# A change to a kernel

A Trainium2 kernel in raw Bass. Each change is traced through the code before it is run; then its result is given, and at the end why.

## The inputs

From the reference program:

~~~python
kernel_name = 'mk_gnn_resnorm_d2_gnn_r32_97d25c'
~~~

The reference program's inputs, by name, type and shape:

~~~text
x: float32 [3125, 256]
src: int32 [50000]
dst: int32 [50000]
edge_weight: float32 [50000]
L0_gnn_W: float32 [512, 256]
L0_gnn_b: float32 [256]
L1_gnn_Wl0: float32 [256, 256]
L1_gnn_Wr0: float32 [256, 256]
L1_gnn_att0: float32 [8, 32]
L1_gnn_b0: float32 [256]
L1_gnn_Wl1: float32 [256, 256]
L1_gnn_Wr1: float32 [256, 256]
L1_gnn_att1: float32 [8, 32]
L1_gnn_b1: float32 [256]
~~~

## The kernel

This version passes the check below. Parts that the changes do not touch are left out, as marked.

~~~python
import concourse.bass as bass
from concourse import mybir
from contextlib import ExitStack
FP32 = mybir.dt.float32
BF16 = mybir.dt.bfloat16
I32 = mybir.dt.int32
ALU = mybir.AluOpType
ACT = mybir.ActivationFunctionType
AX = mybir.AxisListType.X
P = 128
N, D, H, E = 3125, 256, 8, 50000
C = D // H
# ... lines 13 to 16 left out
EB = NB + 1
EP = EB * P
G = 4
PAIRS = (NB + 2 * NT - 1) // 2
NI = -(-2 * PAIRS // G) * G
NG = NI // G
IR = NI // G
K = P // H
WG = K // G
NW = -(-NI // K)
RING = 3 * WG
# ... lines 28 to 34 stand in the diff
PW3 = 3 * D // 2
BIG = 1.0e30
NO_EDGE_DST = float(NP + 800)
# ... lines 38 to 43 left out
class Chain:
    def __init__(self, eng, sem, base=0):
        self.eng, self.sem, self.n = eng, sem, base
    def __call__(self, ins):
        self.n += 1
        ins.then_inc(self.sem, 1)
        self.eng.wait_ge(self.sem, self.n)
def build(nc, x, src, dst, edge_weight, W0, b0, gat, out):
    top = ExitStack()
    def sb(name, shape, dt):
        return top.enter_context(nc.sbuf_tensor(name, shape, dt))
    def dram(name, shape, dt):
        return nc.dram_tensor(name, shape, dt)
    def group_of(value, most):
        return nc.s_assert_within(value, 0, most, skip_runtime_bounds_check_because="visit v is at tile j(v) <= v, and groups + tiles - 1 visits leave v - j(v) < groups")
# ... lines 59 to 62 left out
    def tiles_of(eng, pair, count):
        return nc.values_load_multi_w_load_instructions(JP[0:1, bass.ds(pair, count)], (eng.engine,), min_val=0, max_val=NT - 1,
                                                        skip_runtime_bounds_check_because="a count of tile boundaries, of which there are most")[1]
    stage_no = [0]
    def stage():
        stage_no[0] += 1
        k = stage_no[0]
        ctx = ExitStack()
# ... lines 71 to 75 left out
        def sem(name):
            sems.append(nc.alloc_semaphore(name=f"s{k}_{name}"))
            return sems[-1]
        ps = lambda name, shape: ctx.enter_context(nc.psum_tensor(f"p{k}_{name}", shape, FP32))
        return ctx, sem, ps
    with top:
        src_d = dram("src_sorted", [EB, P], FP32)
        dst_d = dram("dst_sorted", [EB, P], FP32)
        prev_d = dram("prev_dst", [EB, P], FP32)
# ... lines 85 to 91 stand in the diff
        sup_d = dram("rows_by_src", [EP, UW], FP32)
        tab_d = dram("gather_table", [NP + 1, XW], FP32)
        line_d = dram("chunk_lines", [NW, LINE], FP32)
        iota_row = sb("iota_row", [P, P], FP32)
        iota_p = sb("iota_p", [P, 1], FP32)
        minus_p = sb("minus_p", [P, 1], FP32)
        ident = sb("ident", [P, P], FP32)
        ones = sb("ones", [P, P], FP32)
        step_no = sb("step_no", [P, G], FP32)
# ... lines 101 to 103 left out
        gath = sb("gath", [P, RING * G * RW], FP32)
        ROWS = gath[:, :].rearrange("p (i w) -> p i w", w=RW)
        node = sb("node", [P, NT * (RW + PW3)], FP32)
        ACC = node[:, 0:NT * RW].rearrange("p (t w) -> p t w", t=NT)
        PARTS3 = node[:, NT * RW:].bitcast(BF16).rearrange("p (t c w) -> p t c w", t=NT, c=3)
        XL = node[:, NT * (RW + PW3 - D):].rearrange("p (t w) -> p t w", t=NT)
        SUP = node[:, 0:NT * D].rearrange("p (t d) -> p t d", t=NT)
        WGT = node[:, NT * RW:NT * RW + NI]
        POSI = node[:, NT * RW + NI:NT * RW + 2 * NI].bitcast(I32)
# ... lines 113 to 121 stand in the diff
        HOTS = sb("HOTS", [P, 2, G * P], FP32)
        OHT = HOTS
        EDGE_HOTS = HOTS[:, :, :].rearrange("p s n -> p (s n)").bitcast(BF16).rearrange("p (s n) -> p s n", s=4)
        OH = sb("OH", [P, 2, G, P], FP32)
        work = sb("work", [P, 2 * G * D + 2 * G * (D + H)], FP32)
        T = work[:, 2 * G * D:].rearrange("p (s w) -> p s w", s=2)
# ... lines 128 to 137 left out
        ctx, sem, ps = stage()
        with ctx:
# ... lines 140 to 150 left out
            JUNK = tmp_w[:, 8 * EB:9 * EB]
            NX = tmp_w[:, 9 * EB:10 * EB]
            RESET = tmp_w[:, 0:NI]
            small = ctx.enter_context(nc.sbuf_tensor("prep_small", [P, 640], FP32))
            before, down, up = RST[:, 0, 0:P], RST[:, 1, 0:P], RST[:, 2, 0:P]
            RT = small[:, 8:8 + NT]
            CD = small[:, 40:40 + NT + NJ]
# ... lines 158 to 163 left out
            HALF2 = small[:, 288:288 + NJ].bitcast(I32)
            S2 = small[:, 320:320 + NJ]
            OFS = small[:, 352:352 + NJ]
            DOF = small[:, 384:384 + NJ]
# ... lines 168 to 175 stand in the diff
            LE = small[:, 552:552 + G]
            PAST = JUNK[:, 0:G * NJ].rearrange("p (g j) -> p g j", g=G)
            low_rst = RST[:, :, :].rearrange("p w e -> p (w e)")
            rows = [part[:, at + k * G * P:at + (k + 1) * G * P].rearrange("p (g q) -> p g q", g=G)[0:IR]
                    for part, at in ((gath, NT * EB), (low_rst, G * P)) for k in range(6)]
            W0B = WB[:, 0:2 * D]
# ... lines 182 to 188 stand in the diff
            psum_pos = ps("pos", [P, 512])
            psum_tr = [ps(f"tr{k}", [P, 512]) for k in range(4)]
            pad_set, x_loaded, dst_in, src_in, w_in = sem("pad_set"), sem("x_loaded"), sem("dst_in"), sem("src_in"), sem("w_in")
            consts, chain = sem("consts"), sem("chain")
# ... lines 193 to 198 left out
            visits_ready, visits_stored, visits_back = sem("visits_ready"), sem("visits_stored"), sem("visits_back")
            first_in, rows_in, rows_ready, pos_in, skips_ready = sem("first_in"), sem("rows_in"), sem("rows_ready"), sem("pos_in"), sem("skips_ready")
# ... lines 201 to 204 left out
            def load_edges(eng, tile, flat, done):
                eng.dma_start(tile[0:MANY, :], flat[0:MANY * EB].rearrange("(p c) -> p c", c=EB)).then_inc(done, 16)
                eng.dma_start(tile[MANY:P - 1, :], flat[MANY * EB:(P - 1) * EB].rearrange("(p c) -> p c", c=EB)).then_inc(done, 16)
                eng.dma_start(tile[P - 1:P, 0:LAST_EDGES], flat[(P - 1) * EB:E].rearrange("(a c) -> a c", a=1)).then_inc(done, 16)
            with nc.Block() as block:
                @block.sync
                def _(sp):
# ... lines 212 to 223 left out
                    sp.dma_start(sup_d[E:E + P, :], gath[:, 0:UW]).then_inc(zeros_stored, 16)
                    sp.dma_start(sup_d[E + P:EP, :], gath[0:EP - E - P, 0:UW]).then_inc(zeros_stored, 16)
# ... lines 226 to 229 left out
                    sp.dma_start(JP[0:1, :], step_d[:, 0:NI].rearrange("a (c two) -> a c two", two=2)[:, :, 0],
                                 allow_slow_non_contiguous=True).then_inc(steps_back, 16)
                    sp.wait_ge(pos_ready, 1)
                    sp.dma_start(whole(pos_d), POS).then_inc(pos_stored, 16)
# ... lines 234 to 244 stand in the diff
                    sp.wait_ge(first_in, 64)
                    sp.wait_ge(steps_back, 16)
                    sp.wait_ge(visits_back, 32)
                @block.gpsimd
                def _(pool):
                    IMP = dict(allow_small_or_imprecise_dtypes=True)
                    pool.memset(ident[:, :], 0.0).then_inc(consts, 1)
# ... lines 252 to 254 left out
                    pool.memset(ones[:, :], 1.0).then_inc(consts, 1)
                    pool.iota(tile_no[:, :], pattern=[[1, NT]], base=0, channel_multiplier=0, **IMP).then_inc(consts, 1)
                    pool.iota(iota_row[:, :], pattern=[[1, P]], base=0, channel_multiplier=0, **IMP).then_inc(consts, 1)
                    pool.iota(iota_p[:, :], pattern=[[0, 1]], base=0, channel_multiplier=1, **IMP).then_inc(consts, 1)
                    pool.iota(step_no[:, :], pattern=[[IR, G]], base=0, channel_multiplier=1, **IMP).then_inc(consts, 1)
# ... lines 260 to 281 left out
                def _(dve):
# ... lines 283 to 292 left out
                    for j in range(NJ):
                        link(dve.tensor_scalar(JUNK, DF, float(P * (j + 1)), 0.0, ALU.is_lt, ALU.add,
                                               accum_out=CD[:, NT + j:NT + j + 1]))
# ... lines 296 to 346 left out
                    for k in range(NT):
                        dve.scalar_tensor_tensor(CUMv[:, k, :], CUMv[:, k, :], OFF[:, k:k + 1], Mv[:, k, :], ALU.add, ALU.mult).then_inc(placed, 1)
                    dve.wait_ge(rows_in, 20 * 16)
# ... lines 350 to 360 left out
                    dve.tensor_scalar(RS, ST, -BIG, None, ALU.mult)
                    dve.scalar_tensor_tensor(PV2, LC, NOWHERE, VAL, ALU.add, ALU.mult)
                    link(dve.scalar_tensor_tensor(PS, PS, -float(NP), VAL, ALU.add, ALU.mult))
                    dve.tensor_scalar(PS, PS, float(NP), None, ALU.add)
# ... lines 365 to 384 stand in the diff
                def _(act):
                    act.wait_ge(pad_set, 2)
# ... lines 387 to 407 left out
                def _(pe):
                    def turn(t):
# ... lines 410 to 458 left out
        ctx, sem, ps = stage()
        with ctx:
# ... lines 461 to 475 left out
            hot_ready, exp_ready, u_ready, src_ready = sem("hot_ready"), sem("exp_ready"), sem("u_ready"), sem("src_ready")
# ... lines 477 to 492 left out
            with nc.Block() as block:
# ... lines 494 to 587 left out
                def _(pe):
# ... lines 589 to 596 left out
                    for q in range(NG):
# ... lines 598 to 603 left out
                        tiles = tiles_of(pe, 2 * q, 2)
# ... lines 605 to 633 left out
                def _(act):
                    for q in range(NG):
# ... lines 636 to 639 left out
                        for g in range(2):
                            i = G * q + g
                            ins = act.activation(U[:, q % 4, g, 0:D], expd[q % 2][:, g // 2, (g % 2) * D:(g % 2 + 1) * D], ACT.Copy,
                                                 scale=WGT[:, i:i + 1])
# ... lines 644 to 656 left out
                        if 10 <= q < 10 + BANKS:
# ... lines 658 to 660 left out
                            act.activation(RST[:, 4 * b:4 * b + n, 0:P], turn[b % 2][:, 0:n * P].rearrange("p (w e) -> p w e", e=P), ACT.Copy).then_inc(scan_ev, 1)
                        act.wait_ge(apart, q + 1)
                        if q >= 2:
                            act.wait_ge(edge_kept[q % 2], 16 * (q // 2))
                        act.activation(BY_EDGE[:, q % 2, :], APART, ACT.Relu, bias=ones[:, 0:1], scale=-1.0).then_inc(edge_hot, 1)
                @block.gpsimd
                def _(pool):
                    for q in range(NG):
                        pool.wait_ge(u_ready, q + 1)
                        pool.wait_ge(second_half, q + 1)
                        pool.nop(nofuse=True)
                        for g in range(G):
                            i = G * q + g
                            pool.indirect_dma_start(sup_d[:, :], bass.IndirectOffsetOnAxis(POSI[:, i:i + 1], 0), U[:, q % 4, g, :], None,
                                                    bounds_check=EP - 1, oob_is_err=False).then_inc(scattered[q % 4], 16)
                        pool.memset(SPARE[:, q:q + 1], 0.0)
                    for s in range(4):
# ... lines 678 to 741 stand in the diff
            act.activation(PARTS3[:, t, 0, :], rows, ACT.Copy).then_inc(first_of, 1)
        def remainder(eng, t, rows, first_of, last_of, rest_of):
            eng.wait_ge(first_of, t + 1)
            if t >= 4:
                eng.wait_ge(last_of, t - 3)
            eng.tensor_tensor(REST[:, t % 4, :], rows, PARTS3[:, t, 0, :], ALU.subtract).then_inc(rest_of, 1)
        def second_part(act, t, rest_of, second_of):
            act.wait_ge(rest_of, t + 1)
            act.activation(PARTS3[:, t, 1, :], REST[:, t % 4, :], ACT.Copy).then_inc(second_of, 1)
        def last_part(pool, t, second_of, last_of):
            pool.wait_ge(second_of, t + 1)
            pool.tensor_tensor(PARTS3[:, t, 2, :], REST[:, t % 4, :], PARTS3[:, t, 1, :], ALU.subtract).then_inc(last_of, 1)
        ctx, sem, ps = stage()
        with ctx:
# ... lines 756 to 769 left out
            chain, plus, moments, rooted, normed, stored = (
                sem("chain"), sem("plus"), sem("moments"), sem("rooted"), sem("normed"), sem("stored"))
            rows_copied, lin_copied, z_ready, weighted, self_ready = (
# ... lines 773 to 779 left out
            with nc.Block() as block:
                @block.sync
                def _(sp):
                    done = 0
                    for t in range(NT):
                        if done < PARTS and t == max(0, BORDER[done + 1] - 6):
                            sp.wait_ge(normed, done + 1)
                            sp.dma_start(x1_d[:, :].rearrange("(t p) d -> p t d", p=P)[:, span(done)], Xv[:, span(done)]).then_inc(stored, 16)
                            done += 1
                        sp.wait_ge(lin_copied, t + 1)
                        sp.dma_start(tab_d[P * t:P * t + P, :], LR[:, t % DEEP, 0, 0:XW]).then_inc(rows_stored[t % DEEP], 16)
                    sp.wait_ge(stored, 16 * PARTS)
                    for s in range(DEEP):
                        sp.wait_ge(rows_stored[s], 16 * len(range(s, NT, DEEP)))
                @block.gpsimd
                def _(pool):
                    CLEAR = {18: slice(0, 9), 20: slice(9, 17), 22: slice(17, NT)}
                    for t in range(NT):
                        pool.wait_ge(rows_copied, t + 1)
                        if t >= DEEP:
                            pool.wait_ge(self_ready, t - DEEP + 1)
                        pool.tensor_tensor(ZR[:, t % DEEP, :, 0:C], heads(LR[:, t % DEEP, 0, 0:D]), heads(LR[:, t % DEEP, 1, 0:D]),
                                           ALU.add).then_inc(z_ready, 1)
                        remainder(pool, t, LR[:, t % DEEP, 1, 0:D], first_of, last_of, rest_of)
                        if t:
                            last_part(pool, t - 1, second_of, last_of)
                        if t in CLEAR:
                            pool.wait_ge(plus, NT)
                            pool.memset(ACC[:, CLEAR[t]], 0.0)
                    last_part(pool, NT - 1, second_of, last_of)
                @block.scalar
                def _(act):
# ... lines 812 to 843 left out
                def _(pe):
                    def transpose(t):
                        if t in BORDER:
                            pe.wait_ge(normed, BORDER.index(t) + 1)
                        if t >= 2:
                            pe.wait_ge(flat_x, t - 1)
                        for k in range(2):
                            ins = pe.transpose(psum_x[t % 2][:, k * P:(k + 1) * P], Xv[:, t, k * P:(k + 1) * P], ident[:, :])
                        ins.then_inc(turned_x, 1)
# ... lines 853 to 867 left out
                def _(dve):
# ... lines 869 to 891 left out
                    def tile(t):
                        Zt = ZR[:, t % DEEP, :, 0:C]
                        dve.wait_ge(z_ready, t + 1)
                        dve.scalar_tensor_tensor(Zt, Zt, 0.0, heads(VEC[:, 2, :]), ALU.max, ALU.mult).then_inc(weighted, 1)
# ... lines 896 to 907 left out
        for layer, (_, _, _, bias) in enumerate(gat):
            ctx, sem, ps = stage()
            with ctx:
                expd = [ps(f"expd{k}", [P, 2, 512]) for k in range(2)]
# ... lines 912 to 918 stand in the diff
                LASTS, FIRSTS = rows[0:1, 0:KX], rows[0:1, KX:2 * KX]
                CARRIED, FACTOR, HANDED = rows[:, 2 * KX:2 * KX + 2], rows[:, 2 * KX + 2:2 * KX + 2 + H], rows[:, 2 * KX:2 * KX + 2 + H]
                def own_buf(name, shape):
                    return ctx.enter_context(nc.sbuf_tensor(f"{name}{layer}", shape, FP32))
                SC = own_buf("scores", [P, 2, H, K])
                FWD = own_buf("forward", [P, P + 1])
                BWD = own_buf("backward", [P, P + 1])
# ... lines 926 to 942 left out
                expanded, lin_ready, plus, weighted, scored = (
                    sem("expanded"), sem("lin_ready"), sem("plus"), sem("weighted"), sem("scored"))
                by_row, ends_ready, in_rows, carried, copied, grow_ready = (
# ... lines 946 to 959 stand in the diff
                def chunk_at(t, past):
                    for u in range(NW):
                        if WG * u + groups(u) - 1 + past == t:
                            return u
                    return None
# ... lines 965 to 970 stand in the diff
                def weigh(eng, q, g0, g1, by):
                    R = slots(q, g0, g1)[:, :, 0:D].rearrange("p g (h c) -> p g h c", h=H)
                    return eng.tensor_tensor(R, R, by.unsqueeze(3).broadcast_to([P, g1 - g0, H, C]), ALU.mult)
                with nc.Block() as block:
                    @block.sync
                    def _(sp):
# ... lines 977 to 980 left out
                        def of_edges(a):
                            if a >= 4:
                                sp.wait_ge(hots, a - 3)
                            sp.dma_start(EDGE_HOTS[:, a % 4, :], of_tile_d[a]).then_inc(edge_in[a % 4], 16)
                        def ahead(sp):
                            sp.dma_start(VEC[:, 0, :], bias.rearrange("(a n) -> a n", a=1).broadcast_to([P, D])).then_inc(next_in, 16)
# ... lines 987 to 1006 left out
                        sp.wait_ge(expanded, NG)
# ... lines 1008 to 1011 left out
                    def _(pool):
                        def gather(q):
                            if q >= RING:
                                pool.wait_ge(summed, 2 * (q - RING + 1))
                            pool.nop(nofuse=True)
                            for g in range(G):
                                i = G * q + g
                                pool.indirect_dma_start(ROWS[:, i % (RING * G), 0:XW], None, tab_d[:, :],
                                                        bass.IndirectOffsetOnAxis(SRCI[:, i:i + 1], 0)).then_inc(gathered[q % RING], 16)
                        for q in range(NG):
                            gather(q)
# ... lines 1023 to 1028 stand in the diff
                            tiles = tiles_of(pe, 2 * q, 2)
# ... lines 1030 to 1044 stand in the diff
                            if t + 1 < NG:
                                expand(t + 1)
                            u = chunk_at(t, 1)
                            if u is not None:
                                pe.wait_ge(ends_ready, u + 1)
# ... lines 1050 to 1058 stand in the diff
                                if a < END_OF_ROWS:
# ... lines 1060 to 1067 stand in the diff
                                        ins = pe.matmul(sums[k][:, 0:RW], OH[:, a % 2, g, :], slots(a, g, g + 1)[:, 0, :], start=(g % 2 == 0), stop=(g % 2 == 1))
                                    ins.then_inc(summed, 1)
                            if u is not None:
                                pe.wait_ge(copied, u + 1)
# ... lines 1072 to 1083 stand in the diff
                        Tv = T.rearrange("p s (g h c) -> p s g h c", g=G, h=H)
                        dve.memset(SC[:, :, :, :], -BIG)
                        dve.memset(FWD[:, :], -BIG)
                        dve.memset(rows[0:1, 0:2 * KX], -BIG)
                        dve.memset(line[:, :], -BIG).then_inc(set_up, 1)
                        def product(q):
# ... lines 1090 to 1105 stand in the diff
                            dve.wait_ge(lin_ready, q + 1)
                            dve.tensor_reduce(SC[:, q // WG % 2, :, k:k + G].rearrange("p h k -> p k h"), Tv[:, q % 2], AX, ALU.add).then_inc(scored, 1)
                        def ends(u):
                            dve.wait_ge(by_row, u + 1)
                            if u:
                                dve.wait_ge(final, u)
                            link(dve.tensor_tensor_scan(FWD[:, 1:P + 1], RST[:, u, 0:P], BY_ROW, -BIG, ALU.add, ALU.max))
                            dve.tensor_tensor_scan(BWD[:, ::-1], RST[:, u, :][:, ::-1], FWD[:, ::-1], -BIG, ALU.add, ALU.max).then_inc(ends_ready, 1)
# ... lines 1114 to 1131 left out
                        def shift(u):
                            n = G * groups(u)
                            TOP = FINAL.rearrange("p (h k) -> p k h", h=H)[:, 0:n, :]
                            dve.wait_ge(final, u + 1)
                            if u:
                                dve.wait_ge(exps, 2 * u)
                            dve.tensor_tensor(SHIFTED[:, 0:n, :], SC[:, u % 2, :, 0:n].rearrange("p h k -> p k h"), TOP, ALU.subtract).then_inc(shifted, 1)
                            dve.tensor_tensor(at_chunk(u, n)[:, :, XW:RW], TOP, END[:, K * u:K * u + n].unsqueeze(2).broadcast_to([P, n, H]),
                                              ALU.mult).then_inc(shifted, 1)
# ... lines 1141 to 1153 left out
                        def next_weights():
                            WT = LBC[:, :, :].rearrange("p s n -> p (s n)").bitcast(FP32)[:, 0:2 * D].rearrange("p (k d) -> p k d", k=2)
                            dve.wait_ge(next_in, 64)
                            dve.wait_ge(expanded, NG)
# ... lines 1158 to 1162 left out
                        tiles = fresh = None
                        for t in range(STEPS):
                            batch = sums_at(t)
# ... lines 1166 to 1170 left out
                            if u is not None:
                                ends(u)
                            if t < NG:
# ... lines 1174 to 1188 stand in the diff
                                    add_sum(a - 1, 1, tiles)
                                if v is not None and a == batch[0]:
                                    shift(v)
                                if a % WG == 0:
                                    tiles = fresh
                                    if a:
                                        grow(a // WG, tiles[0])
                            if not batch:
# ... lines 1197 to 1203 left out
                    def _(act):
                        Tv = T.rearrange("p s (g h c) -> p s g h c", g=G, h=H)
                        def relu(q):
                            act.wait_ge(gathered[q % RING], 64 * (q // RING + 1))
                            if q >= 2:
                                act.wait_ge(scored, q - 1)
                            act.activation(Tv[:, q % 2, :, :, C], slots(q, 0, G)[:, :, D:XW], ACT.Copy).then_inc(lin_ready, 1)
# ... lines 1211 to 1241 left out
                        for t in range(STEPS):
                            batch = sums_at(t)
# ... lines 1244 to 1259 left out
            ctx, sem, ps = stage()
            with ctx:
# ... lines 1262 to 1267 left out
                top_ready, exps_ready, chain, shares_ready, own_ready, gelu_in, gelu_ready = (
# ... lines 1269 to 1332 left out
                        def _(sp):
                            for t in range(NT):
                                sp.wait_ge(lin_copied, t + 1)
                                sp.dma_start(tab_d[P * t:P * t + P, :], LR[:, t % DEEP, 0, 0:XW]).then_inc(rows_stored[t % DEEP], 16)
                            for s in range(DEEP):
                                sp.wait_ge(rows_stored[s], 16 * len(range(s, NT, DEEP)))
# ... lines 1339 to 1387 left out
                            def transpose(t):
                                if t in BORDER:
                                    pe.wait_ge(x_ready, BORDER.index(t) + 1)
                                if t >= 2:
                                    pe.wait_ge(evacuated, t - 1)
                                for k in range(2):
                                    ins = pe.transpose(psum_t[t % 2][:, k * P:(k + 1) * P], Xv[:, t, k * P:(k + 1) * P], ident[:, :])
                                ins.then_inc(transposed, 1)
# ... lines 1396 to 1458 left out
                        def _(sp):
                            for k in range(PIECES):
                                sp.dma_start(X1[:, span(k)], x1_d[:, :].rearrange("(t p) d -> p t d", p=P)[:, span(k)]).then_inc(x1_in[k], 16)
                            for k in range(PIECES):
                                sp.wait_ge(normed, BORDER[k + 1])
                                t0, t1 = BORDER[k], min(BORDER[k + 1], NT - 1)
                                sp.dma_start(out[t0 * P:t1 * P, :].rearrange("(t p) d -> p t d", p=P), Xv[:, t0:t1, :]).then_inc(stored, 16)
                            sp.dma_start(out[(NT - 1) * P:N, :], Xv[0:TAIL, NT - 1, :]).then_inc(stored, 16)
                            sp.wait_ge(stored, 16 * (PIECES + 1))
                        @block.gpsimd
                        def _(pool):
                            own_parts(pool)
# ... lines 1471 to 1493 left out
                        def _(pe):
                            for t in range(NT):
                                if t in BORDER:
                                    k = BORDER.index(t)
                                    pe.wait_ge(x1_in[k], 16)
                                if t >= DEEP and t % 2 == 0:
                                    pe.wait_ge(normed, t - DEEP + 2)
                                pe.matmul(joint(t), ident[:, :], Xv[:, t, :], start=True, stop=False)
                                pe.matmul(joint(t), ident[:, :], X1[:, t, :], start=False, stop=False)
                                pe.wait_ge(gelu_ready, k + 1)
                                pe.matmul(joint(t), ident[:, :], XL[:, t, :], start=False, stop=True).then_inc(joined, 1)
# ... lines 1505 to 1538 left out
    arrays, ins = {}, []
# ... lines 1540 to 1548 left out
~~~

## The check

Each version is built for the chip and then run in the instruction-level simulator with its race detector on. The run must end, and the outputs must be finite and agree with the reference within bounds. A version can fail by a data race, a semaphore race, a deadlock, NaN or inf, wrong values, a read of memory that it has not written, or a refusal by the build. The simulator fills memory that was never written with NaN and refuses most reads of bytes that still belong to an earlier tile. The race detector takes semaphore waits and drains, with what follows from them, as order. Queue order serves between TensorE's matmuls and transposes, except in the row-tile case below; on another engine it does not order a compute instruction's write after an earlier compute instruction's read, whatever the distance. It also counts as data races, when nothing orders them, two engines on one PSUM bank and 32-partition quadrant, reads included; two matmuls from different row tiles of one tiling mode into one bank and quadrant; and two Pool instructions in which different Q7 cores both read or both write the same 16 partitions, the cores being counted from each operand's start partition. A wait on an engine's compute instruction covers its earlier compute instructions. Most reads of SBUF or PSUM bytes last written under another tensor's name are refused, padding included.

## Change 1, to the kernel above

~~~diff
--- before.py
+++ after.py
@@ -28,7 +28,7 @@
 LAG = 2 * WG - 2
 LINE = H * (K + 1) + P
 NJ = NT - 1
-VS = EB // G + NJ
+VS = EB // 2 + NJ
 XW = D + H
 RW = D + 2 * H
 UW = D + 1
@@ -85,7 +85,7 @@
         next_d = dram("next_dst", [EB, P], FP32)
         pos_d = dram("position", [EB, P], FP32)
         w_d = dram("weight", [EB, P], FP32)
-        step_d = dram("step_tables", [1, NI + P], I32)
+        step_d = dram("step_tables", [1, NI + VS], I32)
         loc_d = dram("local_rows", [NI, P], BF16)
         to_tile_d = dram("hots_by_node", [NG, P, G * P], BF16)
         of_tile_d = dram("hots_by_edge", [NG, P, G * P], BF16)
@@ -113,9 +113,9 @@
         NLOC = sb("NLOC", [P, NI], FP32)
         END = sb("END", [P, NI], FP32)
         SRCI = sb("SRCI", [P, NI], I32)
-        JROW = sb("JROW", [1, P], I32)
+        JROW = node[0:1, 7936:7936 + VS].bitcast(I32)
         JP = sb("JP", [1, NI // 2], I32)
-        FIRST = sb("FIRST", [P, P], FP32)
+        FIRST = node[:, 7936 + VS:7936 + 2 * VS]
         RST = sb("RST", [P, NW, P + 1], FP32)
         OWN = sb("OWN", [P, NT, H], FP32)
         LBC = sb("LBC", [P, 4, G * P], BF16)
@@ -168,8 +168,8 @@
             VB = small[:, 416:416 + NJ]
             VBI = small[:, 448:448 + NJ].bitcast(I32)
             VBJ = small[:, 480:480 + NJ].bitcast(I32)
-            JC = small[:, 512:512 + G + 1]
-            JI = small[:, 520:520 + G + 1].bitcast(I32)
+            JC = small[:, 512:512 + G + 2]
+            JI = small[:, 520:520 + G + 2].bitcast(I32)
             BIX = small[:, 528:528 + G].bitcast(I32)
             BF = small[:, 536:536 + G]
             J128 = small[:, 544:544 + G]
@@ -182,7 +182,7 @@
             XTP = HOTS[:, :, :].rearrange("p s n -> p (s n)")[:, 0:2 * D].rearrange("p (s d) -> p s d", s=2)
             PS, PD, PP, PW, PV2, PN, VAL, ST, RS, LC, EN = rows[:11]
             LB16 = ctx.enter_context(nc.sbuf_tensor("loc16", [P, G, P], BF16))
-            TI = FIRST[:, :].bitcast(I32)
+            TI = FIRST.bitcast(I32)
             psum_off = ps("off", [P, 512])
             psum_bnd = ps("bnd", [P, 512])
             psum_edge = ps("edge", [P, 512])
@@ -234,11 +234,11 @@
                     sp.wait_ge(rows_ready, 1)
                     sp.dma_start(loc_d[:, :].rearrange("(g p) q -> p g q", p=IR), LB16[0:IR, :, :]).then_inc(loc_stored, 16)
                     sp.wait_ge(visits_ready, 1)
-                    sp.dma_start(step_d[0, NI:].rearrange("(p a) -> p a", a=1), JI[:, G:G + 1],
+                    sp.dma_start(step_d[0, NI:].rearrange("(g p) -> p g", p=IR), JI[0:IR, G:G + 2],
                                  allow_slow_non_contiguous=True).then_inc(visits_stored, 16)
                     sp.wait_ge(visits_stored, 16)
-                    sp.dma_start(JROW[0:1, :], step_d[:, NI:]).then_inc(visits_back, 16)
-                    sp.dma_start(TI, step_d[:, NI:].broadcast_to([P, P])).then_inc(visits_back, 16)
+                    sp.dma_start(JROW, step_d[:, NI:]).then_inc(visits_back, 16)
+                    sp.dma_start(TI, step_d[:, NI:].broadcast_to([P, VS])).then_inc(visits_back, 16)
                     sp.wait_ge(loc_stored, 16)
                     for q in range(4):
                         sp.dma_start(LBC[:, q, :], locals_of(q)).then_inc(first_in, 16)
@@ -365,20 +365,21 @@
                     link(dve.tensor_scalar(PV2, PV2, -1.0, NOWHERE, ALU.mult, ALU.add))
                     dve.tensor_copy(LB16[0:IR, :, :], LC).then_inc(rows_ready, 1)
                     link(dve.tensor_copy(VBI, psum_bnd[:, 0:NJ]))
-                    link(dve.tensor_scalar(VBJ, VBI, 9, None, ALU.arith_shift_right))
+                    link(dve.tensor_scalar(VBJ, VBI, 8, None, ALU.arith_shift_right))
                     link(dve.tensor_copy(VB, VBJ))
                     link(dve.tensor_tensor(VB, VB, tile_no[:, 1:NT], ALU.add))
-                    link(dve.tensor_scalar(JUNK[:, 0:NJ], VB, iota_p[:, 0:1], 0.0,
-                                           ALU.is_le, ALU.add, accum_out=JC[:, G:G + 1]))
-                    dve.tensor_copy(JI[:, G:G + 1], JC[:, G:G + 1]).then_inc(visits_ready, 1)
+                    for g in range(2):
+                        link(dve.tensor_scalar(JUNK[:, 0:NJ], VB, step_no[:, g:g + 1], 0.0,
+                                               ALU.is_le, ALU.add, accum_out=JC[:, G + g:G + g + 1]))
+                    dve.tensor_copy(JI[:, G:G + 2], JC[:, G:G + 2]).then_inc(visits_ready, 1)
                     dve.wait_ge(pos_in, 4 * 16)
                     link(dve.scalar_tensor_tensor(PP, PP, -SKIP, VAL, ALU.add, ALU.mult))
                     dve.tensor_scalar(PP, PP, SKIP, None, ALU.add).then_inc(skips_ready, 1)
                     dve.wait_ge(trans, 2)
                     dve.tensor_copy(SRCI[:, :], psum_tr[1][:, 0:NI]).then_inc(evac, 1)
                     dve.wait_ge(visits_back, 32)
-                    link(dve.tensor_copy(T[:, 0, 0:P], TI))
-                    dve.tensor_scalar(FIRST[:, :], T[:, 0, 0:P], float(P), None, ALU.mult)
+                    link(dve.tensor_copy(T[:, 0, 0:VS], TI))
+                    dve.tensor_scalar(FIRST, T[:, 0, 0:VS], float(P), None, ALU.mult)
                     dve.wait_ge(trans, 6)
                     dve.tensor_copy(POSI, psum_tr[1][:, 0:NI]).then_inc(evac, 1)
                 @block.scalar
@@ -678,64 +679,92 @@
                         pool.wait_ge(scattered[s], 64 * len(range(s, NG, 4)))
         ctx, sem, ps = stage()
         with ctx:
-            U = gath[:, 0:4 * G * UW].rearrange("p (s g w) -> p s g w", s=4, g=G)
-            LS = ctx.enter_context(nc.sbuf_tensor("src_local", [P, 2, G], FP32))
+            DEEP, LOADED = 16, 8
+            U = gath[:, 0:DEEP * 2 * UW].rearrange("p (s g w) -> p s g w", s=DEEP, g=2)
+            HOT = OH[:, :, :, :].rearrange("p s (b g) n -> p (s b) g n", g=2)
             sums = [ps(f"sums{k}", [P, 512]) for k in range(4)]
-            rows_in = [sem(f"rows_in{k}") for k in range(4)]
-            loc_ready, hot_ready, sum_ready, added = sem("loc_ready"), sem("hot_ready"), sem("sum_ready"), sem("added")
-            turns = VS // 4
-            sup_rows = sup_d[:, :].rearrange("(m p g) w -> m p g w", g=G, p=P)
+            rows_in = [sem(f"rows_in{k}") for k in range(DEEP)]
+            LS = ctx.enter_context(nc.sbuf_tensor("src_local", [P, 4, 2], FP32))
+            FAR = work[:, 0:4 * P].rearrange("p (s g n) -> p s g n", s=2, g=2)
+            even_hot, odd_hot, loc_ready, far_ready, sum_ready, added = (
+                sem("even_hot"), sem("odd_hot"), sem("loc_ready"), sem("far_ready"), sem("sum_ready"), sem("added"))
+            def visited(eng, v):
+                n = min(LOADED, VS - v)
+                return nc.values_load_multi_w_load_instructions(JROW[0:1, v:v + n], (eng.engine,), min_val=0, max_val=NJ,
+                                                                skip_runtime_bounds_check_because="a count of tile boundaries, of which there are most")[1]
+            sup_rows = sup_d[:, :].rearrange("(m p g) w -> m p g w", g=2, p=P)
             with nc.Block() as block:
-                def visits(eng, one):
-                    for s in range(4):
-                        one(s, s, 0, s)
-                    with eng.Fori(1, turns) as it:
-                        for s in range(4):
-                            one(4 * it + s, s, it, 4)
-                    for v in range(4 * turns, VS):
-                        one(v, v % 4, turns, 4)
                 @block.sync
                 def _(sp):
-                    def one(v, s, turn, past):
-                        j = sp.value_load(JROW[0:1, bass.ds(v, 1)], min_val=0, max_val=NJ)
-                        m = group_of(v - j, EB // G - 1)
-                        if past == 4:
-                            sp.wait_ge(sum_ready, v - 3)
+                    for v in range(VS):
+                        s = v % DEEP
+                        if v % LOADED == 0:
+                            tiles = visited(sp, v)
+                        m = group_of(v - tiles[v % LOADED], EB // 2 - 1)
+                        if v >= DEEP:
+                            sp.wait_ge(sum_ready, v - DEEP + 1)
                         sp.dma_start(U[:, s], sup_rows[bass.ds(m, 1)].rearrange("a p g w -> (a p) g w")).then_inc(rows_in[s], 16)
-                    visits(sp, one)
+                @block.gpsimd
+                def _(pool):
+                    def local(v):
+                        s = v % DEEP
+                        pool.wait_ge(rows_in[s], 16 * (v // DEEP + 1))
+                        if v >= 8:
+                            pool.wait_ge(far_ready, v // 2 - 3)
+                        pool.tensor_tensor(LS[:, v // 2 % 4, :], FIRST[:, v:v + 1].broadcast_to([P, 2]), U[:, s, :, D], ALU.subtract).then_inc(loc_ready, 1)
+                    for v in range(1, VS, 2):
+                        local(v)
+                @block.scalar
+                def _(act):
+                    def distance(v):
+                        act.wait_ge(loc_ready, v // 2 + 1)
+                        if v >= 4:
+                            act.wait_ge(odd_hot, v // 2 - 1)
+                        for g in range(2):
+                            ins = act.activation(FAR[:, v // 2 % 2, g, :], iota_row[:, :], ACT.Abs, bias=LS[:, v // 2 % 4, g:g + 1])
+                        ins.then_inc(far_ready, 1)
+                    distance(1)
+                    for v in range(1, VS, 2):
+                        if v + 2 < VS:
+                            distance(v + 2)
+                        act.wait_ge(far_ready, v // 2 + 1)
+                        if v >= 4:
+                            act.wait_ge(sum_ready, v - 3)
+                        act.activation(HOT[:, v % 4], FAR[:, v // 2 % 2], ACT.Relu, bias=ones[:, 0:1], scale=-1.0).then_inc(odd_hot, 1)
                 @block.vector
                 def _(dve):
-                    def hots(v, s, turn, past):
-                        dve.wait_ge(rows_in[s], 16 * (turn + 1))
-                        if past >= 2:
-                            dve.wait_ge(sum_ready, v - 1)
-                        dve.tensor_tensor(LS[:, s % 2, :], U[:, s, :, D], FIRST[:, bass.ds(v, 1)].broadcast_to([P, G]), ALU.subtract).then_inc(loc_ready, 1)
-                        dve.wait_ge(loc_ready, v + 1)
-                        dve.tensor_tensor(OH[:, s % 2], iota_row[:, :].unsqueeze(1).broadcast_to([P, G, P]),
-                                          LS[:, s % 2, :].unsqueeze(2).broadcast_to([P, G, P]), ALU.is_equal).then_inc(hot_ready, 1)
-                    def add(v, s, past):
-                        j = dve.value_load(JROW[0:1, bass.ds(v, 1)], min_val=0, max_val=NJ)
+                    now = []
+                    def hots(v):
+                        s = v % DEEP
+                        dve.wait_ge(rows_in[s], 16 * (v // DEEP + 1))
+                        if v >= 4:
+                            dve.wait_ge(sum_ready, v - 3)
+                        dve.scalar_tensor_tensor(HOT[:, v % 4], iota_row[:, :].unsqueeze(1).broadcast_to([P, 2, P]), FIRST[:, v:v + 1],
+                                                 U[:, s, :, D:UW].broadcast_to([P, 2, P]), ALU.add, ALU.is_equal).then_inc(even_hot, 1)
+                    def add(v):
+                        if v % LOADED == 0:
+                            now[:] = visited(dve, v)
+                        j = now[v % LOADED]
                         dve.wait_ge(sum_ready, v + 1)
-                        if past:
+                        if v:
                             dve.wait_ge(added, v)
-                        dve.tensor_tensor(SUP[:, bass.ds(j, 1), :], SUP[:, bass.ds(j, 1), :], sums[s][:, 0:D].unsqueeze(1), ALU.add).then_inc(added, 1)
-                    def one(v, s, turn, past):
-                        hots(v, s, turn, past)
-                        if past >= 2:
-                            add(v - 2, (s - 2) % 4, past - 2)
-                    visits(dve, one)
-                    for v in (VS - 2, VS - 1):
-                        add(v, v % 4, 3)
+                        dve.tensor_tensor(SUP[:, bass.ds(j, 1), :], SUP[:, bass.ds(j, 1), :], sums[v % 4][:, 0:D].unsqueeze(1), ALU.add).then_inc(added, 1)
+                    for v in range(VS):
+                        if v % 2 == 0:
+                            hots(v)
+                        if v >= 3:
+                            add(v - 3)
+                    for v in range(VS - 3, VS):
+                        add(v)
                 @block.tensor
                 def _(pe):
-                    def one(v, s, turn, past):
-                        pe.wait_ge(hot_ready, v + 1)
-                        if past == 4:
+                    for v in range(VS):
+                        pe.wait_ge(odd_hot if v % 2 else even_hot, v // 2 + 1)
+                        if v >= 4:
                             pe.wait_ge(added, v - 3)
-                        for g in range(G):
-                            ins = pe.matmul(sums[s][:, 0:D], OH[:, s % 2, g, :], U[:, s, g, 0:D], start=(g == 0), stop=(g == G - 1))
+                        for g in range(2):
+                            ins = pe.matmul(sums[v % 4][:, 0:D], HOT[:, v % 4, g, :], U[:, v % DEEP, g, 0:D], start=(g == 0), stop=(g == 1))
                         ins.then_inc(sum_ready, 1)
-                    visits(pe, one)
         XT = gath[:, 8 * D:12 * D].rearrange("p (s w) -> p s w", s=2)
         REST = OH[:, :, :, :].rearrange("p s g n -> p (s g n)").rearrange("p (s d) -> p s d", s=4)
         def first_part(act, t, rows, first_of):
@@ -912,7 +941,7 @@
                 sums = [ps(f"sums{k}", [P, 512]) for k in range(2)]
                 turned = ps("turned", [P, 512])
                 factors = ps("factors", [P, 512])
-                BY_ROW = FINAL = turned[:, 0:P]
+                BY_ROW, FINAL = turned[:, 0:P], factors[:, P:2 * P]
                 rows = turned[:, P:]
                 EXPS = factors[:, 0:P].rearrange("p (k h) -> p k h", h=H)
                 KX = H * (K + 1)
@@ -946,14 +975,12 @@
                     sem("by_row"), sem("ends_ready"), sem("in_rows"), sem("carried"), sem("copied"), sem("grow_ready"))
                 handed, maxima, final, shifted, exps, grown, risen = (
                     sem("handed"), sem("maxima"), sem("final"), sem("shifted"), sem("exps"), sem("grown"), sem("risen"))
-                hots, by_act, by_dve, by_pool, summed, added, chain, set_up = (
-                    sem("hots"), sem("by_act"), sem("by_dve"), sem("by_pool"), sem("summed"), sem("added"), sem("chain"), sem("set_up"))
+                hots, by_act, by_dve, by_pool, late_by_pool, summed, added, chain, set_up = (
+                    sem("hots"), sem("by_act"), sem("by_dve"), sem("by_pool"), sem("late_by_pool"), sem("summed"), sem("added"), sem("chain"), sem("set_up"))
                 def sums_at(t):
-                    late = NG - LAG
-                    if t < NG:
-                        return range(t - LAG, t - LAG + 1) if t >= LAG else range(0)
-                    return range(min(NG, late + 2 * (t - NG)), min(NG, late + 2 * (t - NG) + 2))
-                STEPS = NG + LAG // 2 + 1
+                    return range(t - LAG, t - LAG + 1) if LAG <= t < NG + LAG else range(0)
+                STEPS = NG + LAG + 1
+                ALL_BY_POOL = NG - LAG
                 END_OF_ROWS = NG - 2 * WG
                 def groups(u):
                     return min(WG, NG - WG * u)
@@ -965,6 +992,8 @@
                 def at_chunk(u, n):
                     i = K * u % (RING * G)
                     return ROWS[:, i:i + n, :]
+                def apart(q):
+                    return q % 2 == 0
                 def slots(q, g0, g1):
                     i = G * (q % RING)
                     return ROWS[:, i + g0:i + g1, :]
@@ -1023,6 +1052,8 @@
                         for a in range(END_OF_ROWS, NG):
                             pool.wait_ge(exps, 2 * (a // WG) + 2)
                             weigh(pool, a, 0, 2, slots(a, 0, 2)[:, :, D:XW]).then_inc(by_pool, 1)
+                            if a >= ALL_BY_POOL:
+                                weigh(pool, a, 2, G, slots(a, 2, G)[:, :, D:XW]).then_inc(late_by_pool, 1)
                     @block.tensor
                     def _(pe):
                         def expand(q):
@@ -1030,15 +1061,25 @@
                             pe.wait_ge(gathered[q % RING], 64 * (q // RING + 1))
                             if q >= 2:
                                 pe.wait_ge(weighted, q - 1)
-                            pe.matmul(expd[q % 2][:, 0, :].rearrange("p (g n) -> p g n", g=2), ident[:, :], slots(q, 0, 2)[:, :, 0:D],
-                                      start=True, stop=False)
-                            pe.matmul(expd[q % 2][:, 1, 0:D], ident[:, :], slots(q, 2, 3)[:, 0, 0:D], start=True, stop=False)
+                            for k in range(1 if apart(q) else 2):
+                                pe.matmul(expd[q % 2][:, k, :].rearrange("p (g n) -> p g n", g=2), ident[:, :], slots(q, 2 * k, 2 * k + 2)[:, :, 0:D],
+                                          start=True, stop=False)
                             pe.wait_ge(node_in[q % 4], 16 * (q // 4 + 1))
                             for g in range(G):
                                 for c in range(3):
                                     ins = pe.matmul(expd[q % 2][:, g // 2, (g % 2) * D:(g % 2 + 1) * D], LBC[:, q % 4, g * P:(g + 1) * P],
-                                                    PARTS3[:, bass.ds(tiles[g // 2], 1), c, :], start=(g == G - 1 and c == 0), stop=(g >= 1 and c == 2))
+                                                    PARTS3[:, bass.ds(tiles[g // 2], 1), c, :], start=(apart(q) and g >= 2 and c == 0), stop=(c == 2 and (g % 2 == 1 or apart(q) and g == 2)))
                             ins.then_inc(expanded, 1)
+                        def largest(v):
+                            pe.wait_ge(maxima, v + 1)
+                            if v:
+                                pe.wait_ge(shifted, 2 * v)
+                            pe.transpose(FINAL, BWD[:, 0:P], ident[:, :]).then_inc(final, 1)
+                        def by_rows(u):
+                            pe.wait_ge(scored, WG * u + groups(u))
+                            if u:
+                                pe.wait_ge(maxima, u)
+                            pe.transpose(BY_ROW, SC[:, u % 2].rearrange("p h k -> p (h k)"), ident[:, :]).then_inc(by_row, 1)
                         pe.wait_ge(set_up, 1)
                         expand(0)
                         for t in range(STEPS):
@@ -1050,9 +1091,10 @@
                                 pe.transpose(by_head(LASTS)[:, :, 1:K + 1], FWD[:, P:P + 1], ident[:, :])
                                 pe.transpose(by_head(FIRSTS)[:, :, 1:K + 1], BWD[:, 0:1], ident[:, :]).then_inc(in_rows, 1)
                             v = chunk_at(t, 2)
-                            if v is not None:
-                                pe.wait_ge(maxima, v + 1)
-                                pe.transpose(FINAL, BWD[:, 0:P], ident[:, :]).then_inc(final, 1)
+                            if v is not None and t < NG:
+                                largest(v)
+                            if t == NG - 1:
+                                by_rows(NW - 1)
                             for a in sums_at(t):
                                 pe.wait_ge(hots, a + 1)
                                 pe.wait_ge(exps, 2 * (a // WG) + 2)
@@ -1060,8 +1102,11 @@
                                     pe.wait_ge(by_act, a + 1)
                                 else:
                                     pe.wait_ge(by_pool, a - END_OF_ROWS + 1)
-                                pe.wait_ge(by_dve, a + 1)
+                                if a < ALL_BY_POOL:
+                                    pe.wait_ge(by_dve, a + 1)
                                 for k in range(2):
+                                    if k and a >= ALL_BY_POOL:
+                                        pe.wait_ge(late_by_pool, a - ALL_BY_POOL + 1)
                                     if a:
                                         pe.wait_ge(added, 2 * a - 1 + k)
                                     for g in (2 * k, 2 * k + 1):
@@ -1072,12 +1117,11 @@
                                 pe.transpose(CARRIED[:, 0:1], ENDS[:, 0:P], ident[0:1, 0:1])
                                 pe.transpose(CARRIED[:, 1:2], ENDS[:, P:2 * P], ident[0:1, 0:1])
                                 pe.matmul(FACTOR, LN[0:1, u % 2, KX:KX + P], DROP, start=True, stop=True).then_inc(grow_ready, 1)
+                            if v is not None and t >= NG:
+                                largest(v)
                             u = chunk_at(t, 0)
-                            if u is not None:
-                                pe.wait_ge(scored, WG * u + groups(u))
-                                if u:
-                                    pe.wait_ge(shifted, 2 * u)
-                                pe.transpose(BY_ROW, SC[:, u % 2].rearrange("p h k -> p (h k)"), ident[:, :]).then_inc(by_row, 1)
+                            if u is not None and t < NG - 1:
+                                by_rows(u)
                     @block.vector
                     def _(dve):
                         link = Chain(dve, chain)
@@ -1090,16 +1134,17 @@
                             if q == WG * (NW - 1):
                                 dve.memset(SC[:, (NW - 1) % 2, :, G * groups(NW - 1):], -BIG)
                             SLOPES = VEC[:, 2, :].rearrange("p (h c) -> p h c", h=H)
-                            LAST = Tv[:, q % 2, G - 1, :, 0:C]
+                            PAIRED = Tv[:, q % 2, 2:G, :, 0:C]
+                            TARGETS = expd[q % 2][:, 1, :].rearrange("p (g h c) -> p g h c", g=2, h=H)
+                            BOTH_SLOPES = SLOPES.unsqueeze(1).broadcast_to([P, 2, H, C])
                             dve.wait_ge(expanded, q + 1)
-                            dve.tensor_tensor(LAST, expd[q % 2][:, 1, D:2 * D].rearrange("p (h c) -> p h c", h=H),
-                                              slots(q, G - 1, G)[:, 0, 0:D].rearrange("p (h c) -> p h c", h=H), ALU.add).then_inc(plus, 1)
+                            if apart(q):
+                                dve.tensor_tensor(PAIRED, TARGETS, slots(q, 2, G)[:, :, 0:D].rearrange("p g (h c) -> p g h c", h=H), ALU.add).then_inc(plus, 1)
                             dve.scalar_tensor_tensor(Tv[:, q % 2, 0:2, :, 0:C], expd[q % 2][:, 0, :].rearrange("p (g h c) -> p g h c", g=2, h=H), 0.0,
-                                                     SLOPES.unsqueeze(1).broadcast_to([P, 2, H, C]), ALU.max, ALU.mult)
-                            dve.scalar_tensor_tensor(Tv[:, q % 2, 2, :, 0:C], expd[q % 2][:, 1, 0:D].rearrange("p (h c) -> p h c", h=H), 0.0,
-                                                     SLOPES, ALU.max, ALU.mult)
-                            dve.wait_ge(plus, q + 1)
-                            dve.scalar_tensor_tensor(LAST, LAST, 0.0, SLOPES, ALU.max, ALU.mult).then_inc(weighted, 1)
+                                                     BOTH_SLOPES, ALU.max, ALU.mult)
+                            if apart(q):
+                                dve.wait_ge(plus, q // 2 + 1)
+                            dve.scalar_tensor_tensor(PAIRED, PAIRED if apart(q) else TARGETS, 0.0, BOTH_SLOPES, ALU.max, ALU.mult).then_inc(weighted, 1)
                         def score(q):
                             k = G * (q % WG)
                             dve.wait_ge(weighted, q + 1)
@@ -1174,15 +1219,15 @@
                                 score(t)
                             if v is not None:
                                 maximum(v)
-                            if not batch and t >= LAG:
+                            if t == NG + LAG:
                                 add_sum(NG - 1, 0, tiles)
                                 add_sum(NG - 1, 1, tiles)
                             for a in batch:
                                 if a:
                                     add_sum(a - 1, 0, tiles)
-                                last = a // WG == NW - 1
-                                dve.wait_ge(exps, 2 * (a // WG) + (2 if last else 1))
-                                weigh(dve, a, 2, G, slots(a, 2, G)[:, :, D:XW] if last else EXPS[:, G * (a % WG) + 2:G * (a % WG) + G, :]).then_inc(by_dve, 1)
+                                if a < ALL_BY_POOL:
+                                    dve.wait_ge(exps, 2 * (a // WG) + 1)
+                                    weigh(dve, a, 2, G, EXPS[:, G * (a % WG) + 2:G * (a % WG) + G, :]).then_inc(by_dve, 1)
                                 if u is not None and a == batch[0]:
                                     carry(u)
                                 if a:
~~~

### Trace

1. The hunks in order.
 - `VS` becomes `EB // 2 + NJ`; `step_d` becomes `[1, NI + VS]`.
 - `JROW` and `FIRST` become views of `node` from column 7936.
 - `JC`, `JI` gain a column; `TI` follows `FIRST`; the store and reload of step tables change shape.
 - The preparation shifts by 8 and counts visits for two `step_no` columns.
 - The source-sum stage is rewritten: 16 slots of U, 2-wide groups, even hots on DVE, odd ones by Pool and ACT.
 - Layer stage: `FINAL` moves from bank `turned` to bank `factors`.
 - New `late_by_pool`; `sums_at` gives one step per group; `apart(q)` alters `expand` and `product`; `largest` and `by_rows` replace the inline transposes; the last weighings go to Pool.

2. Sizes. With E=50000, `EB`=392, `NT`=25, `NI`=440, `NG`=IR=110, `NJ`=24 (NB taken as 391, which the sizes fit). `VS` = 196+24 = 220 = 2*IR, so `"(g p) -> p g", p=IR` is [110,2] and matches `JI[0:IR, G:G+2]`. `JC` is 512:518, `JI` 520:526, and `BIX` starts at 528. These fit.

3. Does node[7936:8376] hit a live view? `SUP` ends at 6400, `WGT` at 7240, `POSI` at 7680, and `XL` starts at 10000. `PARTS3` overlaps, but its printed writes come after the source sums. Other users of `node` in stages 1 and 2 are left out. The reload on `sp` stands behind `pos_ready`, `rows_ready` and `visits_stored`. Nothing printed collides.

4. Is the visit table right? A shift by 8 gives 256-edge groups, matching `sup_rows` with g=2, m up to 195. At v=219 the largest boundary gives 195+24=219, so j=24 and m=195. `step_no[:, g]` holds 110*g+p. The in-place path `TI` to `T[:, 0, 0:VS]` to `FIRST` keeps its link, and 220 columns fit in 1056. Correct.

5. Source sums, slots. U takes 16*2*257=8224 of gath's 13056 columns. DMA v=16 into slot 0 waits `sum_ready` 1; matmul 0 waited on `even_hot` 1, whose DVE instruction read U. For odd v=17, `sum_ready` 2 follows `odd_hot`, which follows `far_ready`, then `loc_ready`, then the Pool read. All readers are covered.

6. Odd chain. Pool at v=9 reuses LS slot 0 after `far_ready` 4-3=1, the first distance. ACT `distance(5)` reuses FAR slot 0 after `odd_hot` 1. Relu for v=5 writes HOT slot 1 after `sum_ready` 2, matmul 1. At the tail, v=219 is odd and `v + 2 < VS` stops the prefetch. The value is |iota + 128j - src|, then Relu(1 - that), which is the one-hot; the DVE form `iota + FIRST == U` agrees.

7. Even chain and adds. DVE at v=4 waits `sum_ready` 1; PE at v=4 waits `added` 1, and DVE made add(0) at trip 3. Trips 3 to 219 add 0 to 216, and the tail adds 217 to 219. No cycle appears. The name `DEEP`=16 is also used by later stages; where those set it is left out.

8. `expand` and `product`. For even q, bank 0 gets the identity start and bank 1 starts at g=2, c=0. A second `start` in bank 1 would clear bits, but g=3 has `start=apart and g>=2 and c==0`, so it clears g=2's bits after g=2 finished at c=2; its columns are disjoint and no further g=2 add follows. For odd q both identities start, and the rest accumulate. `plus` reaches q//2+1 at even q. This closes.

9. New `late_by_pool`: Pool issues it for a=104..109, counts 1..6; PE waits a-104+1. DVE weighs only a<104. Range and counts agree.

10. `FINAL` in `factors`. `EXPS = factors[:, 0:P]` and `FINAL = factors[:, P:2 * P]` share one [P,512] fp32 tensor, 2 KiB, one bank. By the Trainium skill's PSUM page, engines must be kept apart by bank and quadrant, disjoint columns included. Does anything order PE's transpose against DVE's reads of `EXPS`?
 PE: `pe.wait_ge(maxima, v + 1)`, then `shifted >= 2 * v`, then `pe.transpose(FINAL, ...)`.
 DVE in one step: `maximum(v)`; `add_sum(a - 1, 0, tiles)`; wait `exps`; `weigh(dve, a, 2, G, EXPS[...])`; only later `shift(v)`, which waits `final`.

11. Run v=1. `chunk_at(t, 2)` gives 4*1+3+2=9, so t=9 and a=3. PE issues `largest(1)` before its sums of step 9, with `maxima` 2 and `shifted` 2 (from `shift(0)`). DVE, past `maximum(1)`, does `add_sum(2, 0)` and then weighs a=3 from `EXPS[:, 14:16, :]` in `factors`. The weigh's `exps >= 1` belongs to chunk 0 and is old.

12. Could another wait order them? `add_sum(2, 0)` can at most need `summed` of group 2, which PE issued at step 8, before `largest(1)`. PE's `by_dve` wait for a=3 comes after `largest(1)`. `chunk_at(9, 1)` is None, since 4u+4=9 has no solution. `expand(10)` waits `weighted` 9, a DVE instruction for product 8, before this weigh. The body of `maximum` is left out, but `final` can follow only `maxima`, and the wait for `final` is in `shift`, after the weigh. So the 128-partition transpose and the weigh are unordered in one bank and all four quadrants.

13. A middle trip, v=10: t=45, a=39, again weigh(39) of chunk 9 beside the transpose of chunk 10. The pattern repeats for most chunks. In the old code the transpose wrote `turned`, a different bank from `EXPS`, so the same missing wait did no harm there.

14. `by_rows(u)` now waits `maxima >= u` rather than `shifted`; with `FINAL` out of `turned` that is the purpose of the move. Its bank `turned` also holds `rows`, whose later users are partly left out; nothing decided there.

15. Weighing. The preparation, the source sums and the split products close on the printed lines. The fault certain by ordering is the PE write of `FINAL` against the DVE read of `EXPS` in bank `factors`, first at v=1 of the first layer. A race detector that works on order should report it whatever the timing; the expected failure is a PSUM bank conflict.

Verdict before the run: it fails with a data race (chance of passing: 8 in 100).

### Result

The version failed with a data race.

~~~text
PsumBankConflict: PSUM bank conflict (core 0): PE WRITE(p5_factors) and the earlier DVE READ(p5_factors) both use PSUM bank 7, partitions 0-31, and nothing orders them: the earlier instruction is DVE instruction #1277 and engine PE is only synchronized with DVE instructions through #1275.
Prior Instruction I-28390 : DVE TensorTensor wait:S[s5_exps]>=1 out=[dt.float32@gath_set+3808:[[13056, 128], [272, 2], [1, 256]]] in=[dt.float32@gath_set+3808:[[13056, 128], [272, 2], [1, 256]], dt.float32@p5_factors_set+112:[[512, 128], [1, 16], [0, 32]]] op=AluOpType.mult  update:S[s5_by_dve]++1
Current Instruction I-20708 :  PE Matmult wait:S[s5_shifted]>=2 out=[dt.float32@p5_factors_set+128:[[512, 128], [1, 128]]] in=[dt.float32@ident_set:[[128, 128], [1, 128]], dt.float32@backward0_set:[[129, 128], [1, 128]]] start_tensor_calc=True stop_tensor_calc=True is_transpose=True tile_size=(128, 128) tile_position=(0, 0)  update:S[s5_final]++1
~~~

## Trying a fix

Steps 10 to 12 found it: DVE #1277 is the a=3 weigh (offset 112, `EXPS[:, 14:16, :]`); the PE write at 128 is `FINAL`. `FINAL` must leave `factors`; all eight banks are taken, so it returns to `turned`, where `by_rows` must again wait for `shifted`.

~~~diff
--- before.py
+++ after.py
@@ -942,5 +942,5 @@
                 turned = ps("turned", [P, 512])
                 factors = ps("factors", [P, 512])
-                BY_ROW, FINAL = turned[:, 0:P], factors[:, P:2 * P]
+                BY_ROW = FINAL = turned[:, 0:P]
                 rows = turned[:, P:]
                 EXPS = factors[:, 0:P].rearrange("p (k h) -> p k h", h=H)
@@ -1079,5 +1079,5 @@
                             pe.wait_ge(scored, WG * u + groups(u))
                             if u:
-                                pe.wait_ge(maxima, u)
+                                pe.wait_ge(shifted, 2 * u)
                             pe.transpose(BY_ROW, SC[:, u % 2].rearrange("p h k -> p (h k)"), ident[:, :]).then_inc(by_row, 1)
                         pe.wait_ge(set_up, 1)
~~~

The transpose and the weigh then use different banks, and `shifted >= 2 * u` covers both reads of `FINAL` before `BY_ROW` overwrites it. At t=109, `largest(26)` precedes `by_rows(27)`, and DVE reaches `shift(26)` without the sums of that step, so no cycle appears. `largest(27)` needs only work before `shift(27)`. The main risk is a fault in the new tail or in left-out ACT lines that the first error hid. Chance of passing: 84 in 100.

The patched version passed the check.

The run confirms that the patched version passes the check; it was not run on a chip. The patch cures the fault and gives up the separate bank for `FINAL`, so `by_rows` again waits for `shift`. The `shifted` wait in `largest` is redundant. "`FINAL` must leave `factors`" is too strong: a `by_dve` wait could order this pair, though no run tried it. The "no cycle" forecast leaned on left-out lines: the bodies of `maximum` and `add_sum`, and the ACT lines that raise `exps`.

## Why change 1 failed

The rule is the check's, and the Trainium skill's PSUM page gives it too: two engines on one bank and quadrant need order, disjoint columns included. Before the change, `BY_ROW = FINAL = turned[:, 0:P]` kept this write out of the bank of `EXPS`, and the `shifted` wait before the next `BY_ROW` guarded the shared columns.

On a chip. The two would do harm when they overlap: the page measures `PSUM_COLLISION`, with wrong data for the reader. This kernel was not run on a chip.

The trace in hindsight. The forecast before the first run was right; steps 10 to 12 decided it. Step 12 is incomplete: it places the wait for `final` in `shift`, but `ends` also waits `final`; `ends(2)` runs at t=12, after the weigh at t=9, so the finding stands. Step 13's "most chunks" holds: it is v=1 through 26, of 28 chunks. Steps 2, 3, 7, 12 and 14 leaned on left-out lines or a guess, such as the value of `NB` and the purpose of the new `by_rows` wait. The result does not settle step 14's doubt about `turned` in the failing version; the patched version has the `shifted` wait there.

To carry over. When a change moves a PSUM view into another tensor, list each other engine that uses that tensor's bank in the same 32-partition quadrants, even on disjoint columns. Check that each access to the moved view is ordered before or after each of those accesses, not only against other accesses to the view.
